# A change to a kernel

A Trainium2 kernel in raw Bass. Each change is traced through the code before it is run; then its result is given, and at the end why.

## The inputs

From the reference program:

~~~python
kernel_name = 'mk_adj_ffn_d1_adj_r2_6eced2'
~~~

The reference program's inputs, by name, type and shape:

~~~text
x: float32 [2048, 512]
adj: float32 [2048, 2048]
L0_ffn_shared_w1: float32 [1024, 512]
L0_ffn_shared_w2: float32 [512, 1024]
L0_ffn_expert_w1: float32 [8, 1024, 512]
L0_ffn_expert_w2: float32 [8, 512, 1024]
L0_ffn_router_w: float32 [8, 512]
L0_ffn_ln_gamma: float32 [512]
L0_ffn_ln_beta: float32 [512]
~~~

## The kernel

This version passes the check below. Parts that the changes do not touch are left out, as marked.

~~~python
from contextlib import ExitStack
import concourse.bass as bass
from concourse import mybir
ALU = mybir.AluOpType
ACT = mybir.ActivationFunctionType
F32 = mybir.dt.float32
F16 = mybir.dt.float16
BF16 = mybir.dt.bfloat16
I32 = mybir.dt.int32
I16 = mybir.dt.int16
AX_X = mybir.AxisListType.X
ds = bass.ds
P = 128
N = 2048
D = 512
F = 1024
E = 8
UNITS = E + 1
NT = N // P
DB = D // P
FB = F // P
EPS = 1e-5
QMIN = 1e-5
Z_GROUPS = [(0, 8, (0, 1, 2, 3, 4, 5, 6, 7)), (8, 4, (0, 1, 2, 3)), (12, 4, (4, 5, 0, 1))]
Y_GROUPS = [(0, 6), (6, 6), (12, 4)]
G0_COLS = Z_GROUPS[0][1] * P
REST = N - G0_COLS
UNROLL = 4
A_SCALE = 256.0
U_SCALE = 16.0
# ... lines 31 to 41 left out
ROUTED_TILES = N // P + E - 1
TILES = NT + ROUTED_TILES
BASE_W = D + 1
RING = 6
AHEAD = RING - 1
PAD = N
ROUTE_TILE = 12
def build(nc, x, adj, adj_t, w1, w2, router_t, gamma, beta, out):
    with ExitStack() as ctx:
        def sb(name, shape, dt):
            return ctx.enter_context(nc.sbuf_tensor(name, shape, dt))
        def sem(name):
            return ctx.enter_context(nc.semaphore(name))
        x1_dram = nc.dram_tensor("x1_scratch", [N, D], F32, kind="Internal").ap()
        h_dram = nc.dram_tensor("h_scratch", [N + P, 2 * D], F16, kind="Internal").ap()
        base_dram = nc.dram_tensor("base_scratch", [N + P, BASE_W], F32, kind="Internal").ap()
# ... lines 58 to 62 left out
        HALF = REST // 2
# ... lines 64 to 66 left out
        a_in = region[:, o:o + 4 * 2 * N].bitcast(F32).rearrange("p (b n) -> p b n", b=4); o += 8 * N
        t_in = region[:, o:o + 2 * 2 * N].bitcast(F32).rearrange("p (b n) -> p b n", b=2)
# ... lines 69 to 71 left out
        xhat = zreg[:, :].bitcast(F32).rearrange("p (t d) -> p t d", t=NT)
# ... lines 73 to 80 left out
        hl_z = work[:, 0:4 * G0_COLS].rearrange("p (b h n) -> p b h n", b=2, h=2)
# ... lines 82 to 98 left out
        part = [work[:, 0:2 * HALF], work[:, 2 * HALF:4 * HALF], hb[:, 0, :], hb[:, 1, :]]
        part = [v.rearrange("p (h n) -> p h n", h=2) for v in part]
# ... lines 101 to 107 left out
        mv4 = sb("mv4", [P, UNROLL, 2], F32)
        r4 = sb("r4", [P, 4, UNROLL], F32)
# ... lines 110 to 113 left out
        power = sb("power", [P, UNROLL], F32)
# ... lines 115 to 163 left out
        before = sb("before", [P, E, E], F32)
        unit = sb("unit", [1, TILES], I32)
        bank = [ctx.enter_context(nc.psum_tensor(f"bank{i}", [P, 512], F32)) for i in range(8)]
        acc = [bank[i][:, :] for i in range(8)]
        pst = [bank[6][:, :].bitcast(F16), bank[7][:, :].bitcast(F16)]
        pst16 = [bank[6][:, :].bitcast(I16), bank[7][:, :].bitcast(I16)]
        ps_h = [[bank[4], bank[5]], [bank[0], bank[1]]]
        ps_y = [bank[2], bank[3]]
        ps_r = bank[7]
        ps_lg = [bank[7], bank[6]]
        CNT0, LIST0 = 64, 256
        ps_cnt = bank[7][:, CNT0:CNT0 + (NT + 1) * E].rearrange("p (t e) -> p t e", e=E)
        ps_list = bank[7][:, LIST0:LIST0 + ROUTED_TILES]
        x_in = [sem("x_in0"), sem("x_in1")]
        small_in = sem("small_in")
        a_loaded = [sem(f"a_loaded{i}") for i in range(4)]
        t_loaded = [sem(f"t_loaded{i}") for i in range(2)]
        consts = sem("consts")
        const0 = sem("const0")
        tri_ok = sem("tri_ok")
        xh_seq = sem("xh_seq")
        xab_ok = sem("xab_ok")
        nm_ok = sem("nm_ok")
        xv_ok = sem("xv_ok")
        xr_ok = sem("xr_ok")
        xc_ok = sem("xc_ok")
        xn_ok = sem("xn_ok")
# ... lines 191 to 196 stand in the diff
        deg_ok = sem("deg_ok")
        deg_root = sem("deg_root")
        dinv_ok = sem("dinv_ok")
        uhi_ok = sem("uhi_ok")
        ulo_ok = sem("ulo_ok")
        p1_step = sem("p1_step")
        parthi_ok = sem("parthi_ok")
        partlo_ok = sem("partlo_ok")
        rest_step = sem("rest_step")
        z_acc = sem("z_acc")
        zhi_ok = sem("zhi_ok")
        zlo_ok = sem("zlo_ok")
        at_loaded = [sem("at_loaded0"), sem("at_loaded1")]
        at_end_loaded = [sem(f"at_end_loaded{i}") for i in range(3)]
        athi_ok = sem("athi_ok")
        atlo_ok = sem("atlo_ok")
        p2_step = sem("p2_step")
        raw_loaded = [sem("raw_loaded0"), sem("raw_loaded1")]
        early_loaded = [sem(f"early_loaded{i}") for i in range(3)]
        abs_ok = sem("abs_ok")
        w_seq = sem("w_seq")
        tern_ok = sem("tern_ok")
        tr_ok = sem("tr_ok")
        turned = sem("turned")
# ... lines 221 to 271 left out
        adj_j = adj.rearrange("(j p) n -> j p n", p=P)
        adjt_j = adj_t.rearrange("(j p) n -> j p n", p=P)
        x_t = x.rearrange("(t p) d -> p t d", p=P)
# ... lines 275 to 277 left out
        XOPS = 2 * UNROLL
# ... lines 279 to 287 left out
        def early(rnd, s):
            if isinstance(rnd, int) and rnd < 2:
# ... lines 290 to 296 left out
                rnd += 1
            return early(rnd, q)
        def by_dma(q):
            return isinstance(q, int) and q < EARLY_CHUNKS and q % 2 == 1
        def turn_count(q):
            return q // 2 + 1 if isinstance(q, int) and q < EARLY_CHUNKS else q + 1 - EARLY_CHUNKS // 2
        def turn_bank(q, b):
            return q // 2 % 2 if isinstance(q, int) and q < EARLY_CHUNKS else b
        def later(g, m, s):
            q = EARLY_CHUNKS + STEPS * m + s
            if s == STEPS - 1:
                return q, 2, m
            if isinstance(m, int) and m == MIXED and s == STEPS - 2:
                return q, 2, EARLY0 - 1
            before = m <= MIXED if isinstance(m, int) else g == 0
            return q, 1, (2 * EARLY_W1 if before else 2 * EARLY_W1 - 1) + (STEPS - 1) * m + s
        block = ctx.enter_context(nc.Block())
        @block.sync
        def _(sp):
            def load_a(j, s, first):
                if not first:
                    sp.wait_ge(slo_ok, j - 3)
                sp.dma_start(a_in[:, s, :], adj_j[ds(j, 1), :, :].rearrange("a p n -> (a p) n")).then_inc(a_loaded[s], 16)
                if not (first and s < 2):
# ... lines 321 to 339 stand in the diff
            sp.dma_start(gb[:, 0, :], gamma.rearrange("(a d) -> a d", a=1).to_broadcast([P, D])).then_inc(small_in, 16)
            sp.dma_start(gb[:, 1, :], beta.rearrange("(a d) -> a d", a=1).to_broadcast([P, D])).then_inc(small_in, 16)
            sp.dma_start(rt[:, :, :], router_t.rearrange("(b p) e -> p b e", p=P)).then_inc(small_in, 16)
            def turn(q):
                q, kind, c = early_at(q)
                dst = (w1t if kind == 1 else w2t)[:, ds(c * CHUNK, CHUNK)]
                sp.wait_ge(tern_ok, q + 1)
                sp.dma_start(dst.bitcast(I16).rearrange("p (k r) -> p k r", r=P), steps16[:, q % 2, :], transpose=True
                             ).then_inc(turned, 16)
            def load_early(rnd, s):
                q, kind, c = early(rnd, s)
                if q >= 3:
                    sp.wait_ge(tern_ok, q - 2)
                    if by_dma(q - 3):
                        turn(q - 3)
                if kind == 1:
                    sp.dma_start(raw_early[q % 3].rearrange("p (a d) -> p a d", a=2),
                                 w1_c[c, :, :, :]).then_inc(early_loaded[q % 3], 16)
                else:
                    sp.dma_start(raw_early[q % 3], w2_c[c, :, :]).then_inc(early_loaded[q % 3], 16)
            def load_w(chunk, b):
                q, kind, c = chunk
                sp.wait_ge(tern_ok, q - 1)
                if kind == 1:
# ... lines 364 to 371 left out
            def macro(g, m, first):
                c0, nc_ = Y_GROUPS[g][0] * P, Y_GROUPS[g][1] * P
                for s in range(STEPS):
# ... lines 375 to 377 left out
                    elif not (first and s < 2):
                        sp.wait_ge(atlo_ok, STEPS * m + s - 1)
                    sp.dma_start(at_end[:, j % 3, :] if g == 2 else at[:, s % 2, 0:nc_],
                                 adjt_j[ds(j, 1), :, c0:c0 + nc_].rearrange("a p n -> (a p) n")
                                 ).then_inc(at_end_loaded[j % 3] if g == 2 else at_loaded[s % 2], 16)
                    if isinstance(m, int) and m == 0 and s < 2:
                        turn(EARLY_CHUNKS - 3 + 2 * s)
                    if not (isinstance(m, int) and m == IDLE):
                        load_w(later(g, m - (g == 2), s), s % 2)
                if g == 0:
                    if first:
                        sp.wait_ge(z_acc, NT)
                    sp.dma_start(xg_r[:, ds(3 * m, 3), :], x_t[:, ds(3 * m, 3), :]).then_inc(xg_in, 16)
# ... lines 391 to 417 left out
            for b in range(2):
                sp.wait_ge(tern_ok, 2 * CHUNKS - 1 + b)
                sp.dma_start(raw[:, b, :].rearrange("p (t d) -> p t d", d=D), x_t[:, 12 + 2 * b:14 + 2 * b, :]
# ... lines 421 to 445 left out
            sp.dma_start(s2bc[:, 0, :], s2_dram[ds(u, 1), :].to_broadcast([P, D])).then_inc(s2_in[0], 16)
        @block.gpsimd
        def _(pool):
            def pool_wait(s, value):
                pool.wait_ge(s, value)
                pool.sem_inc(pool_waits, 1)
            nc.gpsimd.memset(ident[:], 0.0).then_inc(const0, 1)
            nc.gpsimd.memset(ident2[:], 0.0).then_inc(const0, 1)
            nc.gpsimd.memset(ones[:], 1.0).then_inc(const0, 1)
            nc.gpsimd.memset(before[:, :, :], 1.0).then_inc(const0, 1)
            nc.gpsimd.memset(s2[:, :], 0.0).then_inc(const0, 1)
            pool.wait_ge(const0, 5)
            nc.gpsimd.affine_select(out=ident[:], in_=ident[:], compare_op=ALU.not_equal, fill=1.0, base=0,
                                    pattern=[[-1, P]], channel_multiplier=1).then_inc(consts, 1)
            nc.gpsimd.affine_select(out=ident2[:], in_=ident2[:], compare_op=ALU.not_equal, fill=2.0,
                                    base=0, pattern=[[-1, P]], channel_multiplier=1).then_inc(consts, 1)
            nc.gpsimd.affine_select(out=tri[:], in_=ones[:], compare_op=ALU.is_gt, fill=0.0, base=0,
                                    pattern=[[1, P]], channel_multiplier=-1).then_inc(consts, 1)
            nc.gpsimd.memset(unit[:, 0:NT], 0).then_inc(consts, 1)
            nc.gpsimd.memset(power[:, :], -0.5).then_inc(consts, 1)
            nc.gpsimd.affine_select(out=before[:, :, :], in_=before[:, :, :], compare_op=ALU.is_gt, fill=0.0, base=0,
                                    pattern=[[1, E], [-1, E]], channel_multiplier=0).then_inc(consts, 1)
            nc.gpsimd.iota(first_of[:, :], pattern=[[-1, E]], base=E, channel_multiplier=0,
# ... lines 469 to 476 stand in the diff
            def add_identity(j):
                i, s = divmod(j, UNROLL)
                if j < Z_GROUPS[0][1]:
                    pool.wait_ge(sum_ok, j + 1)
                    square = a_in[:, s, j * P:(j + 1) * P]
                else:
                    pool.wait_ge(rest_ok, j + 1)
# ... lines 484 to 492 stand in the diff
                    add_identity(UNROLL * i + s + 1)
                x_root(i + 1)
            for s in range(UNROLL - 1):
                degree_root(NT - UNROLL + s + 1, (s + 1) % 2)
                add_identity(NT - UNROLL + s + 1)
            def norm_pair(t, alone=False, pair=None):
                pair = t // 2 if pair is None else pair
                pool.wait_ge(ln_var, pair + 1)
                nc.gpsimd.tensor_tensor(rb[:, :, 1], rb[:, :, 0], power[:, 0:2], ALU.pow).then_inc(ln_root, 1)
                for b in range(2):
                    if alone:
                        pool.wait_ge(h_ok, t + b + 1)
                        pool.wait_ge(h_stored[b], slot_count(t + b, b))
                        nc.gpsimd.tensor_copy(hb[:, b, 0:D], xb[:, b, :]).then_inc(hhi_ok, 1)
                    pool.wait_ge(hhi_ok, t + b + 1)
                    nc.gpsimd.tensor_tensor(hb[:, b, D:2 * D], xb[:, b, :], hb[:, b, 0:D],
                                            ALU.subtract).then_inc(hlo_ok, 1)
                for b in range(2):
                    pool_wait(hlo_ok, t + b + 1)
                    pool.dma_start(h_dram[ds((t + b) * P, P), :], hb[:, b, :]).then_inc(h_stored[b], 16)
            pool.wait_ge(small_in, 48)
            with pool.Fori(0, Y_GROUPS[2][0] // 2) as i:
                norm_pair(2 * i, pair=i)
# ... lines 516 to 522 left out
            pool.dma_start(h_dram[N:N + P, :], zero_row[:, 0:D].bitcast(F16)).then_inc(pads_stored, 16)
            pool.dma_start(base_dram[N:N + P, :], zero_row).then_inc(pads_stored, 16)
# ... lines 525 to 543 left out
            def scatter(n):
                pool_wait(y_ok, n + 1)
                pool.indirect_dma_start(out=out, out_offset=tokens(n), in_=o_t[:, n % 2, :], in_offset=None,
                                        bounds_check=N - 1, oob_is_err=False).then_inc(out_stored[n % 2], 16)
            for n in range(NT, NT + SLOTS):
                gather_h(n)
            pool.wait_ge(gate_stored, 16)
            for b in range(2):
                pool_wait(y_stored[b], 16 * NT // 2)
            for b in range(2):
                gather_base(NT + b)
            gather_h(NT + SLOTS)
            for n in range(NT, TILES):
                if n + SLOTS + 1 < TILES:
                    gather_h(n + SLOTS + 1)
                scatter(n)
                if n + 2 < TILES:
                    gather_base(n + 2)
            for b in range(2):
                pool.wait_ge(out_stored[b], 16 * ((ROUTED_TILES + 1 - b) // 2))
        @block.scalar
        def _(act):
            def high_s(j, b, first):
                act.wait_ge(sum_ok, j + 1)
                if j < Z_GROUPS[0][1]:
                    act.wait_ge(diag_ok, j + 1)
                if not first:
                    act.wait_ge(p1_step, j - 1)
                    act.wait_ge(slo_ok, j - 1)
                nc.scalar.activation(hl_z[:, b % 2, 0, :], a_in[:, b, 0:G0_COLS], ACT.Copy, scale=A_SCALE).then_inc(shi_ok, 1)
# ... lines 574 to 580 stand in the diff
                nc.scalar.activation(u_hi[:, ds(j * D, D)], xj, ACT.Copy, scale=dinv[:, ds(j, 1)]).then_inc(uhi_ok, 1)
            def x_moment(batch, k):
                s = k % UNROLL
                n = 2 * UNROLL * (batch - 1) + k
                if k == 0:
                    act.wait_ge(x_in[1], 16 * batch)
                if not (isinstance(batch, int) and batch == 1 and k == 0):
                    act.wait_ge(xab_ok, n)
                xt = xhat[:, ds(UNROLL * batch + s, 1), :].rearrange("p a d -> p (a d)")
# ... lines 590 to 600 stand in the diff
                        for k in BEFORE.get(s, ()):
                            x_moment(i + 1, k)
# ... lines 603 to 609 stand in the diff
            def part_high(k):
                if k < 2:
                    act.wait_ge(rest_ok, NT)
                    act.wait_ge(diag_ok, NT)
                    act.wait_ge(p1_step, NT - 1)
                elif k >= 4:
                    act.wait_ge(rest_step, k - 3 - (k - 3 >= NT))
                    if k - 3 == NT:
                        act.wait_ge(z_acc, Z_GROUPS[2][0])
                nc.scalar.activation(part[k % 4][:, 0, :], kept[:, k // NT, k % NT, :], ACT.Copy,
                                     scale=A_SCALE).then_inc(parthi_ok, 1)
            def z_high(g):
                t0, count, banks = Z_GROUPS[g]
                for k in range(count):
                    act.wait_ge(z_acc, t0 + k + 1)
                    nc.scalar.activation(z_hi[:, t0 + k, :], acc[banks[k]], ACT.Copy,
                                         scale=dinvz[:, t0 + k:t0 + k + 1]).then_inc(zhi_ok, 1)
            def sums(chunk, b, src, first=False):
                q, kind, c = chunk
                if not first:
                    act.wait_ge(tern_ok, q - 1)
                for a in range(2):
                    if not (isinstance(q, int) and q == 0 and a == 0):
                        act.wait_ge(abs_ok, 2 * q + a)
# ... lines 634 to 667 left out
            def high(g, J, b, first=False):
# ... lines 669 to 675 left out
                else:
                    act.wait_ge(at_loaded[b], 8 * (J - b) + 16)
                    if not first:
                        act.wait_ge(p2_step, J - 1)
                nc.scalar.activation(dst, src, ACT.Copy, scale=A_SCALE).then_inc(athi_ok, 1)
            def macro(g, m, first, norm_t=None, x1_from=None):
                high_step = 0 if g < 2 or x1_from is not None else 1
                for s in range(STEPS):
                    b = s % 2
                    if not (first and s < 2) and (s != 1 or x1_from is None):
                        high(g, STEPS * m + s, b)
                    past = g == 2 and not (isinstance(m, int) and m == IDLE)
                    mm = m - past
                    if s >= LAG:
                        if not (isinstance(m, int) and m == IDLE):
                            store_w(later(g, mm, s - LAG), (s - LAG) % 2)
                    elif first and s:
                        store_w(early(ROUNDS - 1, s - LAG + early_count(ROUNDS - 1)), (s - LAG) % 2)
                    elif not (first or isinstance(m, int) and m == IDLE + 1):
                        store_w(later(g, mm - 1, s - LAG + STEPS), (s - LAG) % 2)
                    if not (isinstance(m, int) and m == IDLE):
# ... lines 697 to 704 left out
            def h_high(t, b):
                act.wait_ge(h_ok, t + 1)
                if not (isinstance(t, int) and t < 2):
# ... lines 708 to 715 left out
            def store_s2(part, c0, c1, base):
                act.wait_ge(s2t_ok, part + 1)
                for k in range(4):
                    act.dma_start(s2_rows[k, c0:c1, :], s2t[32 * k + c0 - base:32 * k + c1 - base, :]
                                  ).then_inc(s2_stored[part], 16)
# ... lines 721 to 743 left out
            nc.scalar.activation(junk[:, 0:1], power[:, 0:1], ACT.Silu)
            store_x1(2, xg_z)
            def tile(n, b, lead):
                for half in range(2):
                    act.wait_ge(pre_ok, 2 * n + half + 1)
                    if lead >= 1:
                        act.wait_ge(h1lo_ok, 2 * n + half - 1)
                    cols = slice(half * 512, half * 512 + 512)
# ... lines 752 to 757 left out
                    act.wait_ge(h1_ok, 2 * n + half + 1)
                    nc.scalar.activation(h1hl[:, b, 0, cols], h1[:, cols], ACT.Copy, scale=U_SCALE).then_inc(h1hi_ok, 1)
# ... lines 760 to 762 left out
            def store_gate():
                act.wait_ge(gate_ok, 1)
                act.dma_start(base_dram[0:N, D:D + 1].rearrange("(t p) a -> p (t a)", p=P), gate,
# ... lines 766 to 770 left out
            def shared_tile(n, r):
                tile(n, r % 2, min(n, 2) if isinstance(n, int) else 2)
                if not (isinstance(n, int) and n < 2):
                    next_base(n, r % 2)
                if not (isinstance(n, int) and n == 0):
# ... lines 776 to 780 left out
                for b in range(2):
                    shared_tile(2 * i + b, b)
            act.wait_ge(l_ok, NT + 1)
            nc.scalar.activation(ex[:, :, :], lg[:, :, :], ACT.Exp).then_inc(e_ok, 1)
            for n in range(ROUTE_TILE, NT):
                shared_tile(n, n % 2)
                if n == ROUTE_TILE:
                    store_gate()
            tile(NT, 0, 2)
            shared_store(NT - 1, 1)
            tile(NT + 1, 1, 2)
            with act.Fori(NT // 2 + 1, TILES // 2) as i:
                for b in range(2):
                    tile(2 * i + b, b, 2)
            tile(TILES - 1, 0, 2)
        @block.vector
        def _(dve):
            def chained(ins, s, value):
                ins.then_inc(s, 1)
                dve.wait_ge(s, value)
            dve.wait_ge(consts, 7)
            def x_stats(batch, s):
                t = UNROLL * batch + s
                chained(nc.vector.bn_stats(st4[:, s, :], xhat[:, ds(t, 1), :].rearrange("p a d -> p (a d)")),
# ... lines 805 to 835 stand in the diff
                                               in1=halves(t_in[:, b, G0_COLS:N]), op0=ALU.mult, op1=ALU.add,
                                               accum_out=rs[:, b, 1:2]).then_inc(rest_ok, 1)
                deg, safe = dv[:, b, 1:2], dv[:, b, 2:3]
                dve.wait_ge(sum_ok, j + 1)
                dve.wait_ge(rest_ok, j + 1)
                chained(nc.vector.tensor_scalar(deg, rs[:, b, 0:1], rs[:, b, 1:2], 0.5, ALU.add, ALU.mult), deg_seq, j + 1)
                nc.vector.tensor_scalar(safe, deg, 1.0, 1e-30, ALU.add, ALU.max).then_inc(deg_ok, 1)
            def dinv_of(j, b):
                deg, root = dv[:, b, 1:2], dv[:, b, 3:4]
# ... lines 845 to 887 stand in the diff
            dve.wait_ge(dinv_ok, NT)
            nc.vector.tensor_scalar(dinvz[:, :], dinv[:, :], 0.5 / A_SCALE, None, ALU.mult).then_inc(dinvz_ok, 1)
            def part_low(k):
                dve.wait_ge(parthi_ok, k + 1)
                nc.vector.scalar_tensor_tensor(out=part[k % 4][:, 1, :], in0=kept[:, k // NT, k % NT, :],
                                               scalar=A_SCALE, in1=part[k % 4][:, 0, :], op0=ALU.mult,
                                               op1=ALU.subtract).then_inc(partlo_ok, 1)
            def z_low(g):
                t0, count, banks = Z_GROUPS[g]
                for k in range(count):
                    dve.wait_ge(zhi_ok, t0 + k + 1)
                    nc.vector.scalar_tensor_tensor(out=z_lo[:, t0 + k, :], in0=acc[banks[k]],
                                                   scalar=dinvz[:, t0 + k:t0 + k + 1], in1=z_hi[:, t0 + k, :],
                                                   op0=ALU.mult, op1=ALU.subtract).then_inc(zlo_ok, 1)
            def ternary(chunk, b, src, first=False):
                q, kind, c = chunk
                base, n = WOPS * q, 0
                dve.wait_ge(abs_ok, 2 * q + 2)
                if kind == 1:
                    k, width, scale, total = 2, D, s1[:, ds(2 * c, 2)], asum[:, b, 0:2]
                else:
                    k, width, scale, total = 1, F, s2[:, ds(c, 1)], thr[:, b, 1, 1:2]
                    nc.vector.tensor_scalar(total, asum[:, b, 0:1], asum[:, b, 1:2], None, ALU.add).then_inc(w_seq, 1)
                    n += 1
                    dve.wait_ge(w_seq, base + n)
                nc.vector.tensor_scalar(scale, total, 1.0 / width, QMIN, ALU.mult, ALU.max)
                nc.vector.tensor_scalar(thr[:, b, 0, 0:k], total, 1.0 / width, QMIN, ALU.mult, ALU.max).then_inc(w_seq, 1)
# ... lines 915 to 919 left out
                if not first:
# ... lines 921 to 924 left out
                for a in range(k):
                    cols = slice(a * width, (a + 1) * width)
# ... lines 927 to 930 left out
                    ins = nc.vector.tensor_scalar(words, rows, thr[:, b, 0, a:a + 1], None, ALU.mult)
# ... lines 932 to 952 left out
            def turn_s2(part, done):
                dve.wait_ge(tern_ok, done)
                if part:
                    dve.wait_ge(s2_stored[part - 1], 64)
                nc.vector.transpose(s2t[:, :], s2[:, S2_FROM[part]:S2_FROM[part] + 32]).then_inc(s2t_ok, 1)
            def norm_parts(part, t, pair=None):
                pair = t // 2 if pair is None else pair
                if isinstance(t, int) and t >= 12:
# ... lines 961 to 963 left out
                if part == 0:
# ... lines 965 to 972 left out
                    nc.vector.tensor_scalar(rb[:, :, 0], mvb[:, :, 1], 1.0 + EPS, EPS * EPS, ALU.mult,
                                            ALU.add).then_inc(ln_var, 1)
                    return
                dve.wait_ge(ln_root, pair + 1)
                for b in range(2):
                    nc.vector.scalar_tensor_tensor(out=xb[:, b, :], in0=x1[b], scalar=mvb[:, b, 0:1], in1=gb[:, 0, :],
                                                   op0=ALU.subtract, op1=ALU.mult).then_inc(ln_normed, 1)
                for b in range(2):
                    dve.wait_ge(ln_normed, t + b + 1)
                    nc.vector.scalar_tensor_tensor(out=xb[:, b, :], in0=xb[:, b, :], scalar=rb[:, b, 1:2],
                                                   in1=gb[:, 1, :], op0=ALU.mult, op1=ALU.add).then_inc(h_ok, 1)
            def low(g, J, b):
# ... lines 985 to 989 left out
                nc.vector.scalar_tensor_tensor(out=dst[:, 1, :], in0=src, scalar=A_SCALE, in1=dst[:, 0, :],
                                               op0=ALU.mult, op1=ALU.subtract).then_inc(atlo_ok, 1)
            NORM_STEPS = {0: (), 1: (0, 2), 2: (0, 2)}
            def macro(g, m, norm_t=None, x1_from=None, norm_pair=None):
                for s in range(STEPS):
                    b = s % 2
                    if not (isinstance(m, int) and m == 0 and s < 2) and (s != 1 or x1_from is None):
# ... lines 997 to 1000 left out
                    if not (isinstance(m, int) and m == IDLE):
# ... lines 1002 to 1004 left out
            def x1_of_group(g, xg):
# ... lines 1006 to 1010 left out
                for k in range(count):
                    if g == 2 and k % 2 == 0:
                        dve.wait_ge(xz_in[k // 2], 16)
                    nc.vector.scalar_tensor_tensor(out=xg[:, k, :], in0=acc[k], scalar=1.0 / (A_SCALE * U_SCALE),
                                                   in1=x_rows[:, k, :], op0=ALU.mult, op1=ALU.add).then_inc(x1_ok, 1)
            r_n = [0]
            def rstep(ins):
                r_n[0] += 1
                chained(ins, r_seq, r_n[0])
# ... lines 1020 to 1043 left out
            def tile(n, b, shared, lead, u, between=()):
                for half in range(2):
                    dve.wait_ge(m1_ok, n + 1)
                    if lead >= 1:
                        dve.wait_ge(h1_ok, 2 * n + half - 1)
                    nc.vector.tensor_tensor(
                        pre[:, half * 512:(half + 1) * 512].rearrange("p (f t) -> p f t", f=4),
                        ps_h[b][half][:, :].rearrange("p (f t) -> p f t", f=4),
                        s1[:, ds(u * FB + half * 4, 4)].rearrange("p (f a) -> p f a", a=1).to_broadcast([P, 4, P]),
                        ALU.mult).then_inc(pre_ok, 1)
                for work_, *args in between:
                    work_(*args)
                for half in range(2):
                    dve.wait_ge(h1hi_ok, 2 * n + half + 1)
                    cols = slice(half * 512, half * 512 + 512)
                    nc.vector.scalar_tensor_tensor(out=h1hl[:, b, 1, cols], in0=h1[:, cols], scalar=U_SCALE,
                                                   in1=h1hl[:, b, 0, cols], op0=ALU.mult,
                                                   op1=ALU.subtract).then_inc(h1lo_ok, 1)
            def route(n, r=None):
# ... lines 1063 to 1065 left out
                chained(nc.vector.tensor_reduce(row(lg), lgs[:, 0:3 * E].rearrange("p (a e) -> p e a", e=E),
                                                AX_X, ALU.add), l_seq, LO * n + 1)
                chained(nc.vector.tensor_reduce(mx[:, ds(n, 1)], row(lg), AX_X, ALU.max), l_seq, LO * n + 2)
                nc.vector.scalar_tensor_tensor(out=row(key), in0=row(lg), scalar=mx[:, ds(n, 1)], in1=first_of[:, :],
                                               op0=ALU.is_equal, op1=ALU.mult).then_inc(l_ok, 1)
            def output(n, b, shared, lead):
# ... lines 1072 to 1082 left out
                chained(nc.vector.scalar_tensor_tensor(out=scaled, in0=ps_y[b][:, :], scalar=1.0 / U_SCALE, in1=scale,
                                                       op0=ALU.mult, op1=ALU.mult), y_seq, n + 1)
                if shared:
                    nc.vector.tensor_tensor(base_t[:, b, 0:D], base_t[:, b, 0:D], scaled, ALU.add).then_inc(y_ok, 1)
                else:
                    nc.vector.scalar_tensor_tensor(out=o_t[:, b, :], in0=scaled, scalar=base_t[:, b, D:D + 1],
                                                   in1=base_t[:, b, 0:D], op0=ALU.mult, op1=ALU.add).then_inc(y_ok, 1)
            def shared_tile(n, r, routes=(), between=()):
                lead = min(n, 2) if isinstance(n, int) else 2
                tile(n, r % 2, True, lead, 0, between)
                if not (isinstance(n, int) and n == 0):
                    output(n - 1, (r + 1) % 2, True, min(n - 1, 2) if isinstance(n, int) else 2)
                for t in routes:
                    route(t, None if isinstance(t, int) else r + AHEAD)
# ... lines 1097 to 1109 left out
            def rs_(ins):
                q[0] += 1
                chained(ins, rt_seq, q[0])
# ... lines 1113 to 1121 left out
            rs_(nc.vector.tensor_scalar(til[:, 0, :], ps_cnt[:, NT, :], float(P - 1), None, ALU.add))
# ... lines 1123 to 1125 left out
            rs_(nc.vector.tensor_tensor(ahead_of, til[:, 1:2, :].to_broadcast([P, E, E]), before[:, :, :], ALU.mult))
            rs_(nc.vector.tensor_reduce(til[:, 2, :], ahead_of, AX_X, ALU.add))
            rs_(nc.vector.tensor_scalar(til[:, 0, :], til[:, 2, :], float(P), None, ALU.mult))
            rs_(nc.vector.tensor_tensor(sel[:, :, :], ps_cnt[:, 0:NT, :], til[:, 0:1, :].to_broadcast([P, NT, E]),
                                        ALU.add))
            rs_(nc.vector.tensor_tensor(sel[:, :, :], sel[:, :, :], hot16[:, 0:NT, :], ALU.mult))
            rs_(nc.vector.tensor_reduce(top, sel[:, :, :], AX_X, ALU.add))
# ... lines 1133 to 1145 left out
            nc.vector.tensor_tensor(tile_tok, tile_tok, column(tok_pad, ROUTED_TILES), ALU.mult).then_inc(slots_ok, 1)
            dve.wait_ge(e_ok, 1)
            rs_(nc.vector.tensor_reduce(se, ex[:, :, :], AX_X, ALU.add))
# ... lines 1149 to 1152 left out
            rs_(nc.vector.tensor_reduce(tacc, past, AX_X, ALU.add))
            nc.vector.tensor_copy(unit[:, NT:TILES], tacc).then_inc(unit_ok, 1)
            def list_of_tokens():
                dve.wait_ge(list_ok, 1)
                nc.vector.tensor_scalar(lst, ps_list, float(PAD), None, ALU.add).then_inc(lst_ok, 1)
# ... lines 1158 to 1180 left out
        def _(pe):
# ... lines 1182 to 1185 left out
            def block_j(j, s, start, last_one=False):
                pe.wait_ge(ulo_ok, j + 1)
                for k in range(Z_GROUPS[0][1]):
                    c = slice(k * P, (k + 1) * P)
                    last = parts(acc[k], hl_z[:, s % 2, 0, c], hl_z[:, s % 2, 1, c], u_hi[:, ds(j * D, D)],
                                 u_lo[:, ds(j * D, D)], start)
                    if last_one:
                        last.then_inc(z_acc, 1)
                if not last_one:
                    last.then_inc(p1_step, 1)
            pe.wait_ge(consts, 7)
            def turn_w(chunk, b, first):
# ... lines 1198 to 1202 left out
                if not isinstance(q, int) or q >= EARLY_CHUNKS:
# ... lines 1204 to 1206 left out
                for k in range(8):
                    dst = (k % 4) * 2 + k // 4 if kind == 1 else k
                    last = nc.tensor.transpose(pst[bank_][:, dst * P:(dst + 1) * P], tern[:, b, k * P:(k + 1) * P], ident[:, :])
                last.then_inc(tr_ok, 1)
# ... lines 1211 to 1214 left out
            def early_round(g, rnd, first):
                t0, count, banks = Z_GROUPS[g]
                opening, closing = rnd == 2 * (g - 1), rnd == 2 * g - 1
                for k8 in range(ROUND_STEPS):
                    j = ROUND_STEPS * (rnd - 2 * (g - 1)) + k8
                    pe.wait_ge(partlo_ok, ROUND_STEPS * rnd + k8 + 1)
                    opens, closes = opening and k8 == 0, closing and k8 == ROUND_STEPS - 1
                    for k in range(count):
                        if opens:
                            pe.wait_ge(zlo_ok, EVICTED[g][k])
                        s_jk = [part[k8 % 4][:, h, k * P:(k + 1) * P] for h in range(2)]
                        last = parts(acc[banks[k]], *s_jk, u_hi[:, ds(j * D, D)], u_lo[:, ds(j * D, D)], opens)
                        if closes:
                            last.then_inc(z_acc, 1)
                    if not closes:
                        last.then_inc(rest_step, 1)
                    if k8 < (EARLY if g == 1 else EARLY + EARLY_W1) and not (first and k8 == 0):
# ... lines 1232 to 1237 left out
                        turn_w(chunk, (k8 - 1) % 2, first and k8 <= 2)
# ... lines 1239 to 1243 left out
            def macro(g, m, first):
                t0, count = Y_GROUPS[g]
                for s in range(STEPS):
                    b = s % 2
                    late_turn = first and g == 1 and s == 1
                    idle = isinstance(m, int) and m == IDLE
                    if s and not (late_turn or idle):
                        turn_w(later(g, m - (g == 2), s - 1), (s - 1) % 2, False)
                    elif s == 0 and isinstance(m, int) and m == 0:
                        turn_w(early(ROUNDS - 1, early_count(ROUNDS - 1) - 1), 1, False)
                    elif s == 0 and not (isinstance(m, int) and m == IDLE + 1):
# ... lines 1255 to 1259 left out
                    opens = first and s == 0 and g == 0
                    for k in (2, 3, 4, 5, 0, 1) if opens else range(count):
                        if opens:
                            pe.wait_ge(zlo_ok, Z_LAST[k])
                        if first and s == 0 and g:
                            pe.wait_ge(x1_ok, Y_GROUPS[g - 1][0] + k + 1)
                        c = slice(k * P, (k + 1) * P)
                        s_jk = [(hl_end[:, j % 3, h, c] if g == 2 else hl[:, b, h, c]) for h in range(2)]
                        last = parts(acc[k], *s_jk, zj_hi, zj_lo, first and s == 0)
                    last.then_inc(p2_step, 1)
# ... lines 1270 to 1281 left out
            def first_product(n, u):
# ... lines 1283 to 1286 left out
                for f in range(FB):
                    for d in range(DB):
                        w = w1t[:, ds(u * (4 * CHUNK) + (f // 2) * CHUNK + d * 2 * P + (f % 2) * P, P)]
                        for h in range(2):
                            c = (h * DB + d) * P
                            last = nc.tensor.matmul(ps_h[b][f // 4][:, (f % 4) * P:(f % 4 + 1) * P], w,
                                                    ht[n % RING][:, c:c + P], start=(f % 4 == 0 and d == 0 and h == 0),
                                                    stop=False, skip_group_check=True)
                last.then_inc(m1_ok, 1)
            def logits(n):
# ... lines 1297 to 1300 left out
                for d in range(DB):
                    for h in range(2):
                        c = (h * DB + d) * P
                        last = nc.tensor.matmul(lgs[:, 0:3 * E], ht[n % RING][:, c:c + P],
                                                r3[:, d, :, :].rearrange("p a e -> p (a e)"),
                                                start=(d == 0 and h == 0), stop=False, skip_group_check=True)
                last.then_inc(r_ok, 1)
            def second_product(n, u, ahead=None):
# ... lines 1309 to 1312 left out
                for f in range(FB):
# ... lines 1314 to 1316 left out
                    for h in range(2):
                        last = nc.tensor.matmul(ps_y[b][:, :].rearrange("p (d c) -> p d c", d=DB),
                                                h1hl[:, b, h, f * P:(f + 1) * P], w,
                                                start=(f == 0 and h == 0), stop=False, skip_group_check=True)
                last.then_inc(m2_ok, 1)
# ... lines 1322 to 1351 left out
            for t in range(1, NT + 1):
                last = nc.tensor.matmul(ps_r[:, CNT0 + t * E:CNT0 + (NT + 1) * E], ones[:, :],
                                        hot_all[:, 0:(NT + 1 - t) * E], start=False, stop=t == NT, skip_group_check=True)
            last.then_inc(cnt_ok, 1)
# ... lines 1356 to 1359 left out
            for t in range(NT):
                last = nc.tensor.matmul(ps_list, lane_hot[:, :, t], tile_tok[:, t, :], start=t == 0, stop=t == NT - 1,
                                        skip_group_check=True)
            last.then_inc(list_ok, 1)
# ... lines 1364 to 1374 left out
def kernel(x, adj, L0_ffn_shared_w1, L0_ffn_shared_w2, L0_ffn_expert_w1, L0_ffn_expert_w2, L0_ffn_router_w,
# ... lines 1376 to 1392 left out
    out = nc.dram_tensor("out", (N, D), F32, kind="ExternalOutput").ap()
# ... lines 1394 to 1396 left out
~~~

## The check

Each version is built for the chip and then run in the instruction-level simulator with its race detector on. The run must end, and the outputs must be finite and agree with the reference within bounds. A version can fail by a data race, a semaphore race, a deadlock, NaN or inf, wrong values, a read of memory that it has not written, or a refusal by the build. The simulator fills memory that was never written with NaN and refuses most reads of bytes that still belong to an earlier tile. The race detector takes semaphore waits and drains, with what follows from them, as order. Queue order serves between TensorE's matmuls and transposes, except in the row-tile case below; on another engine it does not order a compute instruction's write after an earlier compute instruction's read, whatever the distance. It also counts as data races, when nothing orders them, two engines on one PSUM bank and 32-partition quadrant, reads included; two matmuls from different row tiles of one tiling mode into one bank and quadrant; and two Pool instructions in which different Q7 cores both read or both write the same 16 partitions, the cores being counted from each operand's start partition. A wait on an engine's compute instruction covers its earlier compute instructions. Most reads of SBUF or PSUM bytes last written under another tensor's name are refused, padding included.

## Change 1, to the kernel above

~~~diff
--- before.py
+++ after.py
@@ -191,6 +191,9 @@
         sum_ok = sem("sum_ok")
         rest_ok = sem("rest_ok")
         diag_ok = sem("diag_ok")
+        first_half = sem("first_half")
+        first_rest = sem("first_rest")
+        x_rest = sem("x_rest")
         shi_ok = sem("shi_ok")
         slo_ok = sem("slo_ok")
         deg_seq = sem("deg_seq")
@@ -321,19 +324,23 @@
                     sp.wait_ge(rest_ok, j - 1)
                 sp.dma_start(t_in[:, s % 2, :], adjt_j[ds(j, 1), :, :].rearrange("a p n -> (a p) n")
                              ).then_inc(t_loaded[s % 2], 16)
-            load_a(0, 0, True)
-            sp.dma_start(xhat[:, 0:UNROLL, :], x_t[:, 0:UNROLL, :]).then_inc(x_in[0], 16)
+            for c in (slice(0, G0_COLS), slice(G0_COLS, N)):
+                half = first_half if c.start == 0 else first_rest
+                sp.dma_start(a_in[:, 0, c], adj_j[0, :, c]).then_inc(half, 16)
+                sp.dma_start(t_in[:, 0, c], adjt_j[0, :, c]).then_inc(half, 16)
+            sp.dma_start(xhat[:, 0:1, :], x_t[:, 0:1, :]).then_inc(x_in[0], 16)
             def load_x(batch):
                 sp.dma_start(xhat[:, ds(UNROLL * batch, UNROLL), :], x_t[:, ds(UNROLL * batch, UNROLL), :]
                              ).then_inc(x_in[1], 16)
             load_a(1, 1, True)
+            sp.dma_start(xhat[:, 1:UNROLL, :], x_t[:, 1:UNROLL, :]).then_inc(x_rest, 16)
+            load_a(2, 2, True)
             load_x(1)
-            for s in range(2, UNROLL):
-                load_a(s, s, True)
+            load_a(3, 3, True)
             with sp.Fori(1, NT // UNROLL - 1) as i:
                 for s in range(UNROLL):
                     load_a(UNROLL * i + s, s, False)
-                    if s == 0:
+                    if s == 1:
                         load_x(i + 1)
             for s in range(UNROLL):
                 load_a(NT - UNROLL + s, s, False)
@@ -469,8 +476,11 @@
                            allow_small_or_imprecise_dtypes=True).then_inc(consts, 1)
             pool.wait_ge(consts, 7)
             def x_root(batch):
-                pool.wait_ge(xv_ok, batch + 1)
+                pool.wait_ge(xv_ok, batch + 2)
                 nc.gpsimd.tensor_tensor(r4[:, 1, :], r4[:, 0, :], power[:, :], ALU.pow).then_inc(xr_ok, 1)
+            def x_first_root(part, c):
+                pool.wait_ge(xv_ok, part + 1)
+                nc.gpsimd.tensor_tensor(r4[:, 1, c], r4[:, 0, c], power[:, c], ALU.pow).then_inc(xr_ok, 1)
             def degree_root(j, b):
                 pool.wait_ge(deg_ok, j + 1)
                 nc.gpsimd.tensor_tensor(dv[:, b, 3:4], dv[:, b, 2:3], power[:, 0:1], ALU.pow).then_inc(deg_root, 1)
@@ -484,9 +494,10 @@
                     g, c = divmod(j * P - G0_COLS, REST // 2)
                     square = kept[:, g, j, c:c + P]
                 nc.gpsimd.tensor_tensor(square, square, ident2[:, :], ALU.add).then_inc(diag_ok, 1)
+            add_identity(0)
             degree_root(0, 0)
-            add_identity(0)
-            x_root(0)
+            x_first_root(0, slice(0, 1))
+            x_first_root(1, slice(1, UNROLL))
             for i in range(NT // UNROLL - 1):
                 for s in range(UNROLL):
                     degree_root(UNROLL * i + s + 1, (s + 1) % 2)
@@ -574,7 +585,7 @@
             def high_u(i, s):
                 j = UNROLL * i + s
                 xj = xhat[:, ds(j, 1), :].rearrange("p a d -> p (a d)")
-                act.wait_ge(xc_ok, i + 1)
+                act.wait_ge(xc_ok, 1 if j == 0 else i + 2)
                 nc.scalar.activation(xj, xj, ACT.Identity, bias=r4[:, 3, s:s + 1], scale=r4[:, 2, s:s + 1]).then_inc(xn_ok, 1)
                 act.wait_ge(dinv_ok, j + 1)
                 act.wait_ge(xn_ok, j + 1)
@@ -590,11 +601,12 @@
                 if k < UNROLL:
                     nc.scalar.activation(junk[:, :], xt, ACT.Copy, accum_out=xsum[:, 0, s:s + 1]).then_inc(xab_ok, 1)
                 else:
-                    act.wait_ge(nm_ok, batch + 1)
+                    act.wait_ge(nm_ok, batch + 2)
                     nc.scalar.activation(junk[:, :], xt, ACT.Square, bias=mv4[:, s, 0:1],
                                          accum_out=xsum[:, 1, s:s + 1]).then_inc(xab_ok, 1)
             BEFORE = {3: (6, 7)}
             AFTER = {0: (0, 1, 2), 1: (3,), 2: (4, 5)}
+            AFTER_FIRST = {1: (0, 1), 2: (2, 3, 4, 5)}
             def stream_round(i, last):
                 for s in range(UNROLL):
                     if not last:
@@ -603,7 +615,7 @@
                     high_s(UNROLL * i + s, s, isinstance(i, int) and i == 0 and s < 2)
                     high_u(i, s)
                     if not last:
-                        for k in AFTER.get(s, ()):
+                        for k in (AFTER if i else AFTER_FIRST).get(s, ()):
                             x_moment(i + 1, k)
             for i in range(NT // UNROLL):
                 stream_round(i, i == NT // UNROLL - 1)
@@ -805,31 +817,41 @@
                         xh_seq, XOPS * batch + 2 * s + 1)
                 dve.sem_inc(dve_waits, 1)
                 nc.vector.bn_aggr(mv4[:, s, :], st4[:, s, :]).then_inc(xh_seq, 1)
-            def x_first():
-                dve.wait_ge(xh_seq, XOPS)
-                nc.vector.tensor_scalar(r4[:, 0, :], mv4[:, :, 1], EPS, None, ALU.add).then_inc(xv_ok, 1)
-                chained(nc.vector.tensor_scalar(mv4[:, :, 0], mv4[:, :, 0], -1.0, None, ALU.mult), nm_ok, 1)
+            def x_first(part, c):
+                dve.wait_ge(xh_seq, 2 * c.stop)
+                nc.vector.tensor_scalar(r4[:, 0, c], mv4[:, c, 1], EPS, None, ALU.add).then_inc(xv_ok, 1)
+                chained(nc.vector.tensor_scalar(mv4[:, c, 0], mv4[:, c, 0], -1.0, None, ALU.mult), nm_ok, part + 1)
+            def x_first_scales(part, c):
+                dve.wait_ge(xr_ok, part + 1)
+                nc.vector.tensor_scalar(r4[:, 2, c], r4[:, 1, c], U_SCALE, None, ALU.mult)
+                nc.vector.scalar_tensor_tensor(out=r4[:, 3, c], in0=mv4[:, c, 0], scalar=U_SCALE, in1=r4[:, 1, c],
+                                               op0=ALU.mult, op1=ALU.mult).then_inc(xc_ok, 1)
             def x_mean(batch):
                 dve.wait_ge(xab_ok, 2 * UNROLL * batch - UNROLL)
                 nc.vector.tensor_scalar(mv4[:, :, 0], xsum[:, 0, :], -1.0 / D, None, ALU.mult).then_inc(nm_ok, 1)
             def x_var(batch):
                 dve.wait_ge(xab_ok, 2 * UNROLL * batch)
                 nc.vector.tensor_scalar(r4[:, 0, :], xsum[:, 1, :], 1.0 / D, EPS, ALU.mult, ALU.add).then_inc(xv_ok, 1)
-            def x_scales(batch, first):
-                dve.wait_ge(xr_ok, batch + 1)
-                if not first:
-                    dve.wait_ge(nm_ok, batch + 1)
-                    dve.wait_ge(xn_ok, UNROLL * batch)
+            def x_scales(batch):
+                dve.wait_ge(xr_ok, batch + 2)
+                dve.wait_ge(nm_ok, batch + 2)
+                dve.wait_ge(xn_ok, UNROLL * batch)
                 nc.vector.tensor_scalar(r4[:, 2, :], r4[:, 1, :], U_SCALE, None, ALU.mult)
                 nc.vector.scalar_tensor_tensor(out=r4[:, 3, :], in0=mv4[:, :, 0], scalar=U_SCALE, in1=r4[:, 1, :],
                                                op0=ALU.mult, op1=ALU.mult).then_inc(xc_ok, 1)
             def sums_of(j, s):
                 b = s % 2
-                dve.wait_ge(a_loaded[s], 4 * (j - s) + 16)
-                dve.wait_ge(t_loaded[b], 8 * (j - b) + 16)
+                opening = isinstance(j, int) and j == 0
+                if opening:
+                    dve.wait_ge(first_half, 32)
+                else:
+                    dve.wait_ge(a_loaded[s], 4 * (j - s) + (16 if s else 0))
+                    dve.wait_ge(t_loaded[b], 8 * (j - b) + (16 if b else 0))
                 nc.vector.scalar_tensor_tensor(out=a_in[:, s, 0:G0_COLS], in0=a_in[:, s, 0:G0_COLS], scalar=1.0,
                                                in1=t_in[:, b, 0:G0_COLS], op0=ALU.mult, op1=ALU.add,
                                                accum_out=rs[:, b, 0:1]).then_inc(sum_ok, 1)
+                if opening:
+                    dve.wait_ge(first_rest, 32)
                 halves = lambda v: v.rearrange("p (g n) -> p g n", g=2)
                 nc.vector.scalar_tensor_tensor(out=kept[:, :, ds(j, 1), :].rearrange("p g j n -> p g (j n)"),
                                                in0=halves(a_in[:, s, G0_COLS:N]), scalar=1.0,
@@ -845,43 +867,60 @@
                 dve.wait_ge(deg_root, j + 1)
                 nc.vector.scalar_tensor_tensor(out=dinv[:, ds(j, 1)], in0=deg, scalar=-1.0, in1=root,
                                                op0=ALU.is_gt, op1=ALU.mult).then_inc(dinv_ok, 1)
-            def lows(j, s):
+            def low_s(j, s):
                 b = s % 2
                 dve.wait_ge(shi_ok, j + 1)
                 nc.vector.scalar_tensor_tensor(out=hl_z[:, b, 1, :], in0=a_in[:, s, 0:G0_COLS], scalar=A_SCALE,
                                                in1=hl_z[:, b, 0, :], op0=ALU.mult, op1=ALU.subtract).then_inc(slo_ok, 1)
+            def low_u(j):
                 xj = xhat[:, ds(j, 1), :].rearrange("p a d -> p (a d)")
                 dve.wait_ge(uhi_ok, j + 1)
                 nc.vector.scalar_tensor_tensor(out=u_lo[:, ds(j * D, D)], in0=xj, scalar=dinv[:, ds(j, 1)],
                                                in1=u_hi[:, ds(j * D, D)], op0=ALU.mult,
                                                op1=ALU.subtract).then_inc(ulo_ok, 1)
+            def stream_step(i, s, last):
+                j = UNROLL * i + s
+                more = s < UNROLL - 1 or not last
+                if more:
+                    sums_of(j + 1, (s + 1) % UNROLL)
+                if not last and s == 2:
+                    x_mean(i + 1)
+                if not last and s == 3:
+                    x_var(i + 1)
+                low_s(j, s)
+                low_u(j)
+                if more:
+                    dinv_of(j + 1, (s + 1) % 2)
             def stream_round(i, last):
                 for s in range(UNROLL):
-                    j = UNROLL * i + s
-                    more = s < UNROLL - 1 or not last
-                    first = isinstance(i, int) and i == 0 and s == 0
-                    if first:
-                        lows(j, s)
-                    if more:
-                        sums_of(j + 1, (s + 1) % UNROLL)
-                    if not last and s == 2:
-                        x_mean(i + 1)
-                    if not last and s == 3:
-                        x_var(i + 1)
-                    if not first:
-                        lows(j, s)
-                    if more:
-                        dinv_of(j + 1, (s + 1) % 2)
+                    stream_step(i, s, last)
                 if not last:
-                    x_scales(i + 1, False)
+                    x_scales(i + 1)
+            one, others = slice(0, 1), slice(1, UNROLL)
             sums_of(0, 0)
             dve.wait_ge(x_in[0], 16)
-            for s in range(UNROLL):
+            x_stats(0, 0)
+            x_first(0, one)
+            low_s(0, 0)
+            dinv_of(0, 0)
+            x_first_scales(0, one)
+            dve.wait_ge(x_rest, 16)
+            x_stats(0, 1)
+            low_u(0)
+            for s in range(2, UNROLL):
                 x_stats(0, s)
-            x_first()
-            dinv_of(0, 0)
-            x_scales(0, True)
-            stream_round(0, False)
+            x_first(1, others)
+            sums_of(1, 1)
+            x_first_scales(1, others)
+            for s in range(1, UNROLL - 1):
+                low_s(s, s)
+                dinv_of(s, s % 2)
+                low_u(s)
+                sums_of(s + 1, s + 1)
+            x_mean(1)
+            dinv_of(UNROLL - 1, 1)
+            stream_step(0, UNROLL - 1, False)
+            x_scales(1)
             with dve.Fori(1, NT // UNROLL - 1) as i:
                 stream_round(i, False)
             stream_round(NT // UNROLL - 1, True)
~~~

### Trace

1. The hunks, in order.
 - Three new semaphores: `first_half`, `first_rest`, `x_rest`.
 - SP: block 0 of `adj` and `adj_t` arrives in two column ranges (0:1024, 1024:2048) on the new semaphores. `xhat` tile 0 comes on `x_in[0]` and tiles 1 to 3 on `x_rest`. `load_x(1)` moves after `load_a(2,...)`, and in the loop after s == 1.
 - Pool: `x_root` waits one higher, `x_first_root` handles two column parts of `r4`, and `add_identity(0)` comes first.
 - ACT: `xc_ok` and `nm_ok` targets shift by one, and `AFTER_FIRST` places round 0's moments.
 - DVE: `x_first` and the scales split in two, `a_loaded`/`t_loaded` targets change, `lows` splits, and round 0 is written out by hand.

2. New operands. `adj_j[0, :, c]` is [128, 1024], matching `a_in[:, 0, c]` and `t_in[:, 0, c]`. `x_t[:, 1:UNROLL, :]` and `xhat[:, 1:UNROLL, :]` are both [128, 3, 512]. `r4[:, 0, c]` and `mv4[:, c, 1]` are [128, 1] or [128, 3]. All are fp32, and `r4` and `mv4` are in SBUF, legal for DVE and Pool.

3. Do the load targets still match? Block 0 no longer bumps `a_loaded[0]` or `t_loaded[0]`.
 - `a_loaded[0]`: the first increment is j=4, and the target is 4*(4-0)+0 = 16. For j=8 it is 32, for j=12 it is 48.
 - `a_loaded[1]`: j=1 gives 16, j=5 gives 32.
 - `t_loaded[0]`: j=2 gives 16, j=4 gives 32, j=8 gives 64; arrivals without j=0 are 16, 32, 48, 64.
 - `t_loaded[1]`: j=1 gives 16, j=3 gives 32.
 Every target equals the full count.

4. Can two DMAs on one semaphore confuse a wait? The Trainium skill's DMA page says only the full count means landed. `first_half` gets two DMAs and is awaited at 32, likewise `first_rest`, so both totals are full. `x_rest` has one DMA and is awaited at 16.

5. `x_in[1]` carries batches 1 to 3. Could batch 2's increments meet the wait of 16 meant for batch 1, now that `x_moment(1,0)` sits after `high_u(0,1)`?
 - `load_x(2)` follows `load_a(5,...)`, which waits `sp.wait_ge(rest_ok, j - 1)`, that is 4, from `sums_of(3)`.
 - In the hand-written loop `sums_of(3)` follows `low_u(2)`, which waits `uhi_ok` 3.
 - ACT raises that after `x_moment(1,0)` in its program.
 The wait is therefore passed before batch 2 is issued. `load_x(3)` needs `rest_ok` 8, from `sums_of(7)`, after `low_u(5)` and so `uhi_ok` 6; `x_moment(2,0)` ran after j=4. Ordered.

6. Opening, run by hand for deadlock.
 - DVE `sums_of(0,0)` gives `sum_ok`, `rest_ok` and `deg_ok` 1. `x_stats(0,0)` brings `xh_seq` to 2, and `x_first(0, one)` waits 2*1 = 2; `xv_ok` 1, `nm_ok` 1.
 - `low_s(0,0)` waits `shi_ok` 1: ACT needs `sum_ok` 1 and `diag_ok` 1, and Pool's `add_identity(0)` is first and needs only `sum_ok` 1.
 - `dinv_of(0,0)` needs `deg_root` 1, next on Pool. `x_first_scales(0)` needs `xr_ok` 1, from `x_first_root(0)` after `xv_ok` 1.
 - ACT `high_u` j=0 waits `xc_ok` 1 and `dinv_ok` 1; both exist before DVE waits `uhi_ok` 1 in `low_u(0)`.
 - `x_stats` s=1 chains to 3; s=2 and 3 bring `xh_seq` to 8, and `x_first(1)` waits 2*4 = 8. `xv_ok` 2 frees Pool, giving `xr_ok` 2 and then `xc_ok` 2.
 No cycle so far.

7. Blocks 1 to 3.
 - `low_s(1)` needs `shi_ok` 2: Pool runs `degree_root(1)` on `deg_ok` 2, then `add_identity(1)`. `dinv_of(1)` precedes `low_u(1)`, so ACT's wait on `dinv_ok` 2 is met.
 - ACT's moments 0 and 1 need `x_in[1]` 16; `load_x(1)` sits behind `rest_ok` 1 only.
 - After j=2, moments 2 and 3 raise `xab_ok` to 4. Moment 4 waits `nm_ok` 3, from `x_mean(1)`, which waits `xab_ok` 4 and follows `sums_of(3,3)`, needing only loads behind `rest_ok` 2.
 - `stream_step(0,3)`: `sums_of(4,0)` needs the j=4 load, behind `slo_ok` 1 and `rest_ok` 3. `x_var(1)` waits `xab_ok` 8; moments 6 and 7 come before `high_s(3)`. `low_u(3)` needs `dinv_ok` 4, already made.
 - `x_root(1)` waits `xv_ok` 3, and `x_scales(1)` waits `xr_ok` 3, `nm_ok` 3, `xn_ok` 4. ACT's j=4 waits `xc_ok` 3.
 Progress holds. Middle and last: batch 2 targets 4, batch 3 targets 5, one per round, and round 3 makes none.

8. Reuse of `r4` and `mv4`. Does `x_mean(1)` overwrite `mv4[:, :, 0]` while `x_first_scales(1)` still reads it, on one queue? `xc_ok` 2 is awaited by ACT's j=1, and DVE then waits `uhi_ok` 2 in `low_u(1)`, so the read is finished. `x_var(1)` rewrites `r4[:, 0, :]` after DVE waited `xr_ok` 2. Pool rewrites `r4[:, 1, :]` after `xv_ok` 3, raised behind those DVE reads. ACT's reads of `r4[:, 2:4, s]` finish by `xn_ok` 4.

9. Reuse of `dv` and `rs`. `sums_of(2,2)` rewrites `dv[:, 0, 1:2]`, read by `dinv_of(0,0)`. `low_u(0)` waited `uhi_ok` 1, behind ACT's wait on `dinv_ok` 1. `sums_of(3,3)` against `dinv_of(1,1)` closes through `uhi_ok` 2. `rs` reads close with the chained `deg_seq`.

10. `hl_z`, PE and `xsum`. `block_j` waits only `ulo_ok`; `low_s(j)` precedes `low_u(j)` on DVE in every path, so the low half is covered. `low_s(2)` reuses slot 0 behind `shi_ok` 3, and ACT had waited `p1_step` 1. `xsum` for batch 2 is rewritten after `xc_ok` 3, past `x_mean(1)` and `x_var(1)`.

11. `xhat` in place. ACT overwrites tile 0 after `xc_ok` 1, after `x_stats(0,0)`; tiles 1 to 3 only after `xc_ok` 2, behind their statistics and the `x_rest` wait. The later DMA covers disjoint rows of the buffer.

12. Other waits on the renumbered semaphores could stand in omitted lines; none is printed. The forecast is a pass. The riskiest new access is the hand-ordered `x_mean(1)` write of `mv4`, closed by `low_u(1)`'s wait on `uhi_ok`, with the shared `x_in[1]` closed by `rest_ok` 4.

Verdict before the run: it passes the check (chance of passing: 90 in 100).

### Result

The version passed the check.

## Why change 1 passed

A near version failed with a semaphore race:

~~~text
SemaphoreRace: SP (I-100) increments semaphore 101:x_in1 from 16 to 32 and is not ordered after Activation (I-1499)'s wait for it >= 16, which can be met by SP (I-63) (incremented it to 16) and also by this update: on hardware the wait may pass after either.
~~~

From that version to this one:

~~~diff
--- before.py
+++ after.py
@@ -341,5 +341,5 @@
                 for s in range(UNROLL):
                     load_a(UNROLL * i + s, s, False)
-                    if s == 0:
+                    if s == 1:
                         load_x(i + 1)
             for s in range(UNROLL):
~~~

The easiest place to break is `x_in[1]`, where one count serves several batches. In round 0 the change puts moment 0 of batch 1 after `high_u(0,1)` (`AFTER_FIRST = {1: (0, 1), ...}`), so ACT's wait for 16 comes later than before. The next increment, 16 to 32, must be ordered after that wait, or after the increment to 16 that the wait counted.

The line that secures this is `if s == 1:` before `load_x(i + 1)`. For i = 1 the load follows `load_a(5, ...)`, whose `sp.wait_ge(rest_ok, j - 1)` asks for 4. `rest_ok` 4 comes from `sums_of(3,3)`, after `low_u(2)`, which waits `uhi_ok` 3. ACT raises that in `high_u(0,2)`, after the moment-0 wait.

The near version has `s == 0`. Its load follows `load_a(4, ...)`, which asks only for `slo_ok` 1 and `rest_ok` 3; the latter is made after `low_u(1)` and `uhi_ok` 2, and the former comes earlier still. ACT raises `uhi_ok` 2 before it reaches moment 0, so nothing orders the wait before the increment, and no printed wait that the load follows counts the increment to 16. The message says so: `x_in1` goes from 16 to 32 "and is not ordered after Activation (I-1499)'s wait for it >= 16", which is the wait in `x_moment(1, 0)`, the only printed ACT wait on `x_in[1]` whose target, `16 * batch`, is 16. The rule that a later increment which could also meet a wait races when it is ordered neither after that wait nor after the increments that the wait counted fits the message; the check lists a semaphore race as a failure.

On a chip. No chip run of this version is shown, and a pass in the simulator leaves that open.

The trace in hindsight. Step 5 decided it: it asked exactly the near version's question and closed it with `rest_ok` 4, `uhi_ok` 3 and the place of `x_moment(1,0)`. Recounted, the later batch holds too: `rest_ok` 8 comes from `sums_of(7)`, after `low_u(5)` and `uhi_ok` 6, while moment 0 of batch 2 runs after j = 4. Step 12 put the `mv4` write first and `x_in[1]` second; the near run shows that the second was one edit from failing. The same step left open whether omitted lines hold other waits on the renumbered semaphores; the pass settles that for the check, since no such wait broke the run.

To carry over. When a consumer's wait on a counted semaphore shared by successive loads is moved later, check that the next load's issue still follows that wait, by tracing the issuing engine's waits back to an increment the consumer makes after it, or else that it follows the increments that the wait counted.
